# Layer stack with channel MLPs, grouped attention, linear scan and expert routing

A Trainium2 kernel in raw Bass, and a series of changes to it. Each change is traced through the code, then its result is given.

The kernel keeps the residual `xres` of 16 sequences, each 512 tokens of 128 features, in SBUF and runs one layer after another over it. Each layer is built from `nc.Block`s with one program per engine, and the MLP and scan layers go through the sequences in 8 turns of `W` = 2, with up to four stages (`ahead`, `head`, `middle`, `tail`) in flight. TensorE writes transposes and products into PSUM banks, ScalarE and VectorE copy or combine them into SBUF, GpSimd computes the norms' roots and, with ScalarE, the three-part bf16 splits, and the sync engine issues most of the printed DMAs. Raw semaphores with running counts order the engines: a producer adds one on completion (a DMA adds 16), and a consumer or the next writer waits for the count computed from its turn index.

## The inputs

The reference program's inputs, by name, type and shape:

~~~text
L0_attn_x: float32 [16, 512, 128]
L0_attn_Wq: float32 [128, 128]
L0_attn_Wk: float32 [128, 32]
L0_attn_Wv: float32 [128, 32]
L0_attn_Wo: float32 [128, 128]
L0_ffn_Win: float32 [128, 64]
L0_ffn_bin_: float32 [64]
L0_ffn_W1: float32 [64, 16]
L0_ffn_b1: float32 [64, 16]
L0_ffn_W2: float32 [64, 16]
L0_ffn_b2: float32 [64]
L0_ffn_Wout: float32 [64, 128]
L0_ffn_bout: float32 [128]
L1_attn_W_toP: float32 [128, 64]
L1_attn_W_U: float32 [128, 64, 4]
L1_attn_W_F: float32 [128, 64]
L1_attn_W_V: float32 [64, 4]
L1_attn_W_lam: float32 [64, 64]
L1_attn_B_mat: float32 [64, 64]
L1_attn_C_mat: float32 [64, 64]
L1_attn_W_fromP: float32 [64, 128]
L1_ffn_gate_w: float32 [8, 128]
L1_ffn_w1: float32 [8, 128, 512]
L1_ffn_w2: float32 [8, 512, 128]
~~~

## The kernel

This version passes the check below. Parts that the changes do not touch are left out, as marked.

~~~python
from contextlib import ExitStack
import concourse.bass as bass
from concourse import mybir
F32 = mybir.dt.float32
BF16 = mybir.dt.bfloat16
U32 = mybir.dt.uint32
F32R = mybir.dt.float32r
ALU = mybir.AluOpType
ACT = mybir.ActivationFunctionType
AX = mybir.AxisListType
P = 128
NB = 16
T = 512
D = 128
C = T // P
EPS = 1e-5
NH, NKV = 16, 4
HD = D // NH
GH = NH // NKV
SCALE = HD ** -0.5
PARTS = 3
KQ = PARTS * PARTS * HD
KM = KQ + 2
MASKED = -1.0e38
M = 64
INNER = 16
HT = M * INNER // P
HV = {"qkv": 5, "gate": 4}
E = 8
F = 512
FC = F // P
K = 2 * T // E
PR = 64
W = 2
TURNS = NB // W
PACK = [("ident", P), ("win2", P), ("bin2", 1), ("w1p", HT), ("b1p", HT), ("w2p", HT), ("b2p", 1), ("wout2", D), ("pairsum", P),
        ("mhalf", W * C), ("wu", M * 4), ("wtop", M), ("maskf", P), ("gw", E), ("rowbase", 1),
        ("wq", D), ("wqs", D), ("wk", NKV * HD), ("wks", NKV * HD), ("wv", NKV * HD), ("wo", D)]
PACK_LATE = [("cosq", T), ("sinq", T), ("iota", T)]
def load_constants(nc, w, sb, sem, xres, x_in):
# ... lines 41 to 55 left out
    with ExitStack() as tmp:
        t = lambda n, s, d: tmp.enter_context(nc.sbuf_tensor(n, s, d))
        wout2, w2p, b2p, pairsum, wu, wtop = (h[n] for n in ("wout2", "w2p", "b2p", "pairsum", "wu", "wtop"))
        b1w2 = t("b1w2", [P, HT], F32)
        csum = t("csum", [P, len(HV)], F32)
        wv4 = t("wv4", [P, M * 4], F32)
        ct = t("ct", [PR, PR], F32)
        cps = tmp.enter_context(nc.psum_tensor("cps", [P, 512], F32))
        small_in = sem("small_in")
        fold, fold_mm, cast = sem("fold"), sem("fold_mm"), sem("cast")
        loads = [
            packs[0], (h["yrow"][:], w["bout"].to_broadcast([P, D])), (wv4[:], w["wv4"].to_broadcast([P, M * 4])),
            (h["wtf"][:, M:P], w["wf"]), (h["wlam"][PR:P, :], w["wlam"]), (h["bmat"][:], w["bmat"]),
            (ct[:], w["ct"]), (h["wcw"][0:PR, :], w["wfromp"]), packs[1], (h["cosk"][:], w["cosk"]), (h["sink"][:], w["sink"]),
        ]
        with nc.Block() as block:
            @block.sync
            def _(sp):
                def load_x(i):
                    sp.dma_start(xres[:, i * W:(i + 1) * W, :].rearrange("p n (c d) -> p n c d", c=C),
                                 w["x"][i * W:(i + 1) * W].rearrange("n (c p) d -> p n c d", p=P)).then_inc(x_in[i], 16)
                load_x(0)
                for dst, src in loads:
                    sp.dma_start(dst, src).then_inc(small_in, 16)
                for i in range(1, TURNS):
                    load_x(i)
                sp.wait_ge(small_in, 16 * len(loads))
            @block.vector
            def _(dve):
                v = nc.vector
                dve.wait_ge(small_in, 16 * len(loads))
                v.tensor_copy(h["identb"][:], h["ident"][:])
                v.tensor_copy(h["maskb"][:], h["maskf"][:])
                v.tensor_scalar(h["nb1p"][:], h["b1p"][:], -1.0, None, ALU.mult)
# ... lines 90 to 96 left out
                v.tensor_scalar(h["yrow"][:], h["yrow"][:], 0.5, None, ALU.mult)
                v.tensor_tensor(b1w2[:], w2p[:], h["b1p"][:], ALU.mult).then_inc(fold, 1)
                dve.wait_ge(fold, 1)
                for x, made in enumerate(HV.values()):
                    part = v.tensor_reduce(csum[:, x:x + 1], b1w2[:, 0:made], AX.X, ALU.add)
                part.then_inc(fold, 1)
                dve.wait_ge(fold, 2)
                v.tensor_tensor(csum[:], csum[:], b2p[:].to_broadcast([P, len(HV)]), ALU.add).then_inc(fold, 1)
                v.tensor_tensor(wu[:], wu[:], wv4[:], ALU.mult).then_inc(fold, 1)
                dve.wait_ge(fold, 4)
                v.tensor_reduce(h["wtf"][:, 0:M], wu[:].rearrange("p (m a) -> p m a", a=4), AX.X, ALU.add).then_inc(fold, 1)
                dve.wait_ge(fold, 5)
                v.tensor_tensor(h["wtf"][:, 0:M], h["wtf"][:, 0:M], wtop[:], ALU.add)
                dve.wait_ge(fold_mm, 2)
                v.tensor_scalar(h["gbias"][:], cps[:, 0:len(HV)], 0.5, None, ALU.mult)
                v.tensor_copy(h["wcw"][PR:P, :], cps[PR:P, 128:256]).then_inc(cast, 1)
                dve.wait_ge(cast, 2)
            @block.tensor
            def _(pe):
                pe.wait_ge(small_in, 16 * len(loads))
                pe.wait_ge(fold, 3)
                pe.matmul(cps[:, 0:len(HV)], pairsum[:], csum[:], start=True, stop=True).then_inc(fold_mm, 1)
                pe.matmul(cps[PR:P, 128:256], ct[:], h["wcw"][0:PR, :], start=True, stop=True).then_inc(fold_mm, 1)
    return h
class Norm:
    def __init__(self, nc, name, sb, sem, h, xres):
# ... lines 123 to 152 left out
    def root(self, pool, i):
        pool.wait_ge(self.var_done, i + 1)
        pool.sem_inc(self.pool_turn, 1)
        self.nc.gpsimd.tensor_tensor(self.rstd[:], self.vare[:], self.h["mhalf"][:], ALU.pow).then_inc(self.rstd_done, 1)
    def root_and_shift(self, pool, i):
        self.root(pool, i)
        pool.wait_ge(self.rstd_done, i + 1)
        pool.sem_inc(self.pool_turn, 1)
        self.nc.gpsimd.tensor_tensor(self.shift[:], self.less[:], self.rstd[:], ALU.mult).then_inc(self.shift_done, 1)
    def apply_dve(self, dve, i, xhat_used):
        dve.wait_ge(self.rstd_done, i + 1)
        after(dve, xhat_used, i * W)
        dve.sem_inc(self.dve_turn, 1)
        for b in range(W):
            for c in range(C):
                j = b * C + c
                s = self.nc.vector.tensor_scalar(
                    self.xhat[b][:, c * D:(c + 1) * D], self.xres[:, i * W + b, c * D:(c + 1) * D],
                    self.mv[:, j, 0:1], self.rstd[:, j:j + 1], ALU.subtract, ALU.mult)
            s.then_inc(self.xhat_done, 1)
    def apply(self, act, i):
        act.wait_ge(self.shift_done, i + 1)
        for b in range(W):
            for c in range(C):
                j = b * C + c
                s = self.nc.scalar.activation(
                    self.xhat[b][:, c * D:(c + 1) * D], self.xres[:, i * W + b, c * D:(c + 1) * D],
                    ACT.Identity, bias=self.shift[:, j:j + 1], scale=self.rstd[:, j:j + 1])
            s.then_inc(self.xhat_done, 1)
def moments(dve, norm, i):
    norm.statistics(dve, i)
# ... lines 184 to 222 left out
def transpose_chunks(pe, out, src, ident):
    for c in range(C):
        last = pe.transpose(out[:, c * P:(c + 1) * P], src[:, c * P:(c + 1) * P], ident[:])
    return last
def after(eng, sem, value):
    if not (isinstance(value, int) and value <= 0):
        eng.wait_ge(sem, value)
def is_first(n):
    return isinstance(n, int) and n == 0
# ... lines 232 to 245 left out
def mlp_layer(nc, sem, h, xres, tail_kind, name, x_in=None, q_dram=None, k_dram=None, v_all=None,
# ... lines 247 to 250 left out
    with ExitStack() as tmp:
        t = lambda n, s, d: tmp.enter_context(nc.sbuf_tensor(f"{name}_{n}", s, d))
        s = lambda n: sem(f"{name}_{n}")
        bank = lambda n: tmp.enter_context(nc.psum_tensor(f"{name}_{n}_ps", [P, T], F32))
# ... lines 255 to 271 left out
        if qkv:
            KR = NKV * HD
            TILES = [(f"q{b}", P) for b in range(W)] + [("k", W * KR)]
            NT = len(TILES)
            OUT = [16] * W + [16 * W * PARTS]
# ... lines 277 to 285 left out
            EARLY, LATE = range(NT), range(NT, NT + 2)
# ... lines 287 to 289 left out
        with nc.Block() as block:
            @block.sync
            def _(sp):
                if x_in is not None:
                    for i in range(TURNS):
                        sp.wait_ge(x_in[i], 16)
                        sp.sem_inc(x_loaded, 1)
                with sp.Fori(0, TURNS) as i:
                    if qkv:
                        for b in range(W):
                            sp.wait_ge(p3_done, i * NT + b + 1)
                            sp.dma_start(q_dram[i * W + b].rearrange("(j p) t -> p j t", p=P),
                                         rot[f"q{b}"]["parts"][:]).then_inc(parts_out[b], 16)
                        sp.wait_ge(p3_done, i * NT + NT)
                        for b in range(W):
                            for copy in range(PARTS):
                                sp.dma_start(k_dram[i * W + b].rearrange("(j c p) t -> c p j t", c=PARTS, p=KR)[copy],
                                             rot["k"]["parts"][b * KR:(b + 1) * KR]).then_inc(parts_out[W], 16)
                    else:
                        for b in range(W):
                            sp.wait_ge(norm2.xhat_done, i * W + b + 1)
                            sp.dma_start(xn_dram[bass.ds((i * W + b) * T, T), :].rearrange("(c p) d -> p c d", p=P),
                                         norm2.xhat[b][:].rearrange("p (c d) -> p c d", c=C)).then_inc(xn_out[b], 16)
                if qkv:
                    for x in range(NT):
                        sp.wait_ge(parts_out[x], OUT[x] * TURNS)
                else:
                    for b in range(W):
                        sp.wait_ge(xn_out[b], 16 * TURNS)
            @block.tensor
            def _(pe):
                def channels(i):
                    for j in range(HT):
                        for b in range(W):
                            if j < made:
                                pe.wait_ge(hid_done, (i * W + b) * made + j + 1 if qkv else i * W * made + j * W + b + 1)
                            else:
                                pe.wait_ge(hid_a_done, (i * W + b) * (HT - made) + j - made + 1)
                            mm = pe.matmul(g_ps[b * M:(b + 1) * M, :], h["w2d"][:, j, :], hid[b][j][:],
                                           start=(j == 0), stop=(j == HT - 1))
                            if b == W - 1:
                                mm.then_inc(hid_used, 1)
                def output(i, tail):
                    pe.wait_ge(g_read, i + 1)
# ... lines 334 to 339 left out
                        mm.then_inc(y_full, 1)
                def queries(i, b):
                    for j, wt in enumerate(("wq", "wqs")):
                        if b == 1 and j == 0:
                            after(pe, v_read, i)
                        if b == 0 and j == 0:
                            after(pe, rope_read, i * 2 * NT)
                            pe.wait_ge(x_added, min((i + 2) * W, NB) if isinstance(i, int) else (i + 2) * W)
                        pe.matmul(r_ps[2 * b + j][:], h[wt][:], xhat2_t[b][:], start=True, stop=True).then_inc(rope_full, 1)
                def keys(i):
                    for j, wt in enumerate(("wk", "wks")):
                        pe.wait_ge(rope_read, i * 2 * NT + j + 1)
                        for b in range(W):
                            mm = pe.matmul(r_ps[j][b * KR:(b + 1) * KR, :], h[wt][:], xhat2_t[b][:], start=True, stop=True)
                        mm.then_inc(rope_full, 1)
                def values(i):
                    pe.wait_ge(rope_read, i * 2 * NT + 3)
                    for b in range(W):
                        for c in range(C):
# ... lines 359 to 361 left out
                def turn_second(tail):
                    for b in range(W):
                        pe.wait_ge(norm2.xhat_done, tail * W + b + 1)
                        transpose_chunks(pe, xt2_ps[b], norm2.xhat[b], h["ident"]).then_inc(xt2_full, 1)
                def turn_first(head):
                    for b in range(W):
                        pe.wait_ge(norm1.xhat_done, head * W + b + 1)
                        transpose_chunks(pe, xt_ps[b], norm1.xhat[b], h["ident"]).then_inc(xt_full, 1)
                def project_in(head):
                    for b in range(W):
                        pe.wait_ge(xt_read, head * W + b + 1)
                        pe.matmul(s_ps[b][:], h["win2"][:], xhat_t[b][:], start=True, stop=True).then_inc(s_full, 1)
                def score(tail):
                    pe.wait_ge(xt2_read, tail * W + W)
                    for b in range(W):
                        gate.tensor(pe, tail, b, xhat2_t[b])
                def turn_qkv(ahead, head, middle, tail):
# ... lines 379 to 388 left out
                    if tail is not None:
                        pe.wait_ge(xt2_read, tail * W + W)
                        queries(tail, 0)
                    if head is not None:
# ... lines 393 to 416 left out
            def _(act):
                a = nc.scalar
                def split(tail, steps):
                    for x in steps:
                        if x < NT:
                            r = rot[TILES[x][0]]
                            act.wait_ge(full_done, tail * NT + x + 1)
                            a.activation(r["parts"][:, 0, :], r["a"][:], ACT.Copy).then_inc(p1_done, 1)
                        if 1 <= x <= NT:
                            r = rot[TILES[x - 1][0]]
                            act.wait_ge(r1_done, tail * NT + x)
                            a.activation(r["parts"][:, 1, :], r["b"][:], ACT.Copy).then_inc(p2_done, 1)
                def turn(ahead, head, middle, tail):
                    if middle is not None:
                        act.wait_ge(hid_used, (middle + 1) * HT)
                        a.activation(g_t[:], g_ps[:], ACT.Identity, bias=gbias).then_inc(g_read, 1)
                    if qkv and tail is not None:
                        copy_second(tail)
                        if not is_first(tail):
                            split(tail - 1, EARLY[W:])
                    if head is not None:
                        for b in range(W):
                            act.wait_ge(xt_full, head * W + b + 1)
                            a.activation(xhat_t[b][:], xt_ps[b][:], ACT.Copy).then_inc(xt_read, 1)
                    if qkv and tail is not None and not is_first(tail):
                        split(tail - 1, LATE)
                    if head is not None:
                        for b in range(W):
                            act.wait_ge(s_full, head * W + b + 1)
                            a.activation(s_in[b][:], s_ps[b][:], ACT.Identity, bias=h["bin2"][:]).then_inc(s_read, 1)
                        for b in range(W):
                            act.wait_ge(s_read, head * W + b + 1)
                            for j in range(made, HT):
                                a.activation(hid[b][j][:], s_in[b][:], ACT.Relu, bias=h["b1p"][:, j:j + 1],
                                             scale=h["w1p"][:, j:j + 1]).then_inc(hid_a_done, 1)
                    if not qkv and tail is not None:
                        copy_second(tail)
                    if middle is not None:
                        if not qkv:
                            for b in range(W):
                                after(act, xn_out[b], middle * 16)
                        norm2.apply(act, middle)
                    if qkv and tail is not None:
                        split(tail, EARLY[:W])
                    if qkv and ahead is not None:
                        norm1.apply(act, ahead)
                def copy_second(tail):
                    for b in range(W):
                        act.wait_ge(xt2_full, tail * W + b + 1)
                        a.activation(xhat2_t[b][:], xt2_ps[b][:], ACT.Copy).then_inc(xt2_read, 1)
                pipeline(act, turn)
                if qkv:
# ... lines 469 to 473 left out
            def _(pool):
                g = nc.gpsimd
                def split(tail, steps):
                    for x in steps:
                        if x < NT:
                            r = rot[TILES[x][0]]
                            pool.wait_ge(rope_read, (tail * NT + x) * 2 + 2)
                            pool.sem_inc(pool_turn, 1)
                            g.tensor_tensor(r["a"][:], r["a"][:], r["b"][:], ALU.add).then_inc(full_done, 1)
                        if 1 <= x <= NT:
                            r = rot[TILES[x - 1][0]]
                            pool.wait_ge(full_done, tail * NT + x)
                            pool.wait_ge(p1_done, tail * NT + x)
                            pool.sem_inc(pool_turn, 1)
                            g.tensor_tensor(r["b"][:], r["a"][:], r["parts"][:, 0, :], ALU.subtract).then_inc(r1_done, 1)
                        if x >= 2:
                            r = rot[TILES[x - 2][0]]
                            pool.wait_ge(r1_done, tail * NT + x - 1)
                            pool.wait_ge(p2_done, tail * NT + x - 1)
                            pool.sem_inc(pool_turn, 1)
                            g.tensor_tensor(r["parts"][:, 2, :], r["b"][:], r["parts"][:, 1, :], ALU.subtract).then_inc(p3_done, 1)
                def turn(ahead, head, middle, tail):
                    if head is not None:
                        pool.wait_ge(norm1.xhat_done, (head + 1) * W)
                        pool.sem_inc(bias_turn, 1)
                        for b in range(W):
                            x = xres[:, head * W + b, :].rearrange("p (c d) -> p c d", c=C)
                            bias = g.tensor_tensor(x, x, h["yrow"][:].unsqueeze(1).to_broadcast([P, C, D]), ALU.add)
                        bias.then_inc(bias_added, 1)
                    if qkv and tail is not None and not is_first(tail):
                        split(tail - 1, LATE)
                    if ahead is not None:
                        if qkv:
                            norm1.root_and_shift(pool, ahead)
                        else:
                            norm1.root(pool, ahead)
                    if middle is not None:
                        norm2.root_and_shift(pool, middle)
                    if qkv and tail is not None:
                        split(tail, EARLY)
                pipeline(pool, turn)
                if qkv:
                    split(TURNS - 1, LATE)
            @block.vector
            def _(dve):
                v = nc.vector
                def hidden(i, *parts):
                    for j in range(made):
                        for b in parts:
                            dve.wait_ge(s_read, i * W + b + 1)
                            after(dve, hid_used, (i - 1) * HT + j + 1)
                            v.tensor_scalar(hid[b][j][:], s_in[b][:], h["w1p"][:, j:j + 1], h["nb1p"][:, j:j + 1],
                                            ALU.mult, ALU.max).then_inc(hid_done, 1)
                def rope(i, x):
                    n, rows = TILES[x]
                    after(dve, parts_out[x], i * OUT[x])
                    for j, (dst, tab) in enumerate((("a", "cos"), ("b", "sin"))):
                        dve.wait_ge(rope_full, (i * NT + x) * 2 + j + 1)
                        v.tensor_tensor(rot[n][dst][:], r_ps[(2 * x + j) % 4][0:rows, :], h[tab + n[0]][:], ALU.mult).then_inc(rope_read, 1)
                def turn(ahead, head, middle, tail):
                    if ahead is not None:
                        if x_in is not None:
                            dve.wait_ge(x_loaded, ahead + 1)
                        moments(dve, norm1, ahead)
                    if middle is not None:
                        dve.wait_ge(bias_added, middle + 1)
                        for b in range(W):
                            dve.wait_ge(y_full, middle * W + b + 1)
                            v.tensor_tensor(xres[:, middle * W + b, :], y_ps[b][:], xres[:, middle * W + b, :], ALU.add).then_inc(x_added, 1)
                        dve.wait_ge(x_added, middle * W + W)
                        moments(dve, norm2, middle)
                    if not qkv and head is not None:
                        hidden(head, *range(W))
                    for x in range(NT if qkv else 0):
                        if tail is not None:
                            rope(tail, x)
                        if head is not None and x < W:
                            hidden(head, x)
                    if qkv and tail is not None:
                        dve.wait_ge(v_full, tail + 1)
                        v.tensor_copy(v_all[:, bass.ds(tail * W, W), :],
                                      r_ps[2][:, 0:W * C * KR].rearrange("p (b x) -> p b x", b=W)).then_inc(v_read, 1)
                    if not qkv and tail is not None and not is_first(tail):
                        gate.keep(dve, tail - 1)
                    if not qkv and ahead is not None:
                        norm1.apply_dve(dve, ahead, xt_full)
                pipeline(dve, turn)
                if not qkv:
                    gate.keep(dve, TURNS - 1)
                    gate.softmax(dve)
LA = 3
X_TILES = [[(0, j, 0)] for j in range(GH)] + [[(1, j, 0), (3, j, 384)] for j in range(GH)] + \
          [[(2, 2 * i, 0), (2, 2 * i + 1, 256)] for i in range(GH // 2)]
NX = len(X_TILES)
S_TILES = [(3, (0, 1), 512), (3, (2, 3), 512), (2, (0, 1), 512), (2, (2, 3), 512), (1, (0, 1, 2, 3), 256), (0, (0, 1, 2, 3), 128)]
NS = len(S_TILES)
S_BEFORE = {0: 0, 2: 1, 3: 2, 5: 3, 7: 4, 8: 5}
NG = NKV // 2
DEN = 2 * HD
WEIGH_AT, ROWS_AT, MISC_AT = 2, 3, 7
def attention(nc, sem, h, xres, q_dram, k_dram, v_all):
    m_dram = nc.dram_tensor("row_max", [2, 2, NH * C, P], BF16, kind="Internal").ap()
    with ExitStack() as tmp:
        t = lambda n, s, d: tmp.enter_context(nc.sbuf_tensor(f"at_{n}", s, d))
        ps = lambda n, s, d: tmp.enter_context(nc.psum_tensor(f"at_{n}_ps", s, d))
# ... lines 579 to 617 left out
        FIRST, LAST = (0, 0, 0), (NB - 1, 1, NB // 2 - 1)
        def use(n, g, rows):
            if is_first(n):
                return LA - 1 + g + (0 if rows else 1)
            if isinstance(n, int) and n == NB - 1 and g > 1:
                return n * 2 * NKV - 1 + 2 + g
            return n * 2 * NKV - 1 + 2 * g + (0 if rows else 1)
        with nc.Block() as block:
# ... lines 626 to 658 left out
            def _(pe):
# ... lines 660 to 696 left out
                def turn_output(n, p, at):
                    pe.wait_ge(o_copied, n * NG + p + 1)
                    pe.wait_ge(misc_read, at)
                    transpose_chunks(pe, misc, o_t[p], h["ident"]).then_inc(misc_full, 1)
                def turn_normal(at):
                    pe.wait_ge(misc_read, at)
# ... lines 703 to 747 left out
            def _(act):
                a = nc.scalar
                def copy_rows(n, g, at):
                    act.wait_ge(misc_full, at + 1)
                    after(act, m2_done, n * NKV + g - 1)
                    a.activation(m_row[g % 2][:], misc[0:GH * C, 0:P], ACT.Copy).then_inc(misc_read, 1)
                def copy_output(n, p):
                    act.wait_ge(pv_done, n * NKV + (p + 1) * 2)
                    a.activation(o_t[p][:], o_ps[:], ACT.Copy).then_inc(o_copied, 1)
# ... lines 757 to 759 left out
                def step(n, u, r):
                    for g in range(NKV):
                        ahead_rows = later(n, u, r, g, LA - 1)
                        after(act, pv_done, n * NKV + g - 1)
                        for i in range(NX):
                            act.wait_ge(x_full, (n * NKV + g) * NX + i + 1)
                            a.activation(p_sb[g % 2][:, i, :], x_ps[i % 2][:], ACT.Exp, scale=SCALE).then_inc(x_read, 1)
                            if i == WEIGH_AT and g == 0 and not is_first(n):
                                copy_output(n - 1, 1)
                            elif i == WEIGH_AT and g == 2:
                                copy_output(n, 0)
                            if i == ROWS_AT + 1 and ahead_rows is not None:
                                copy_rows(ahead_rows[0], ahead_rows[3], use(n, g, True))
                            if i == MISC_AT + 1 and g == 1 and not is_first(n):
                                copy_normal(use(n, g, False))
                def first():
                    for g in range(LA - 1):
                        copy_rows(0, g, g)
                def flush():
# ... lines 779 to 831 left out
            def _(dve):
                v = nc.vector
                def maxima(n, u, r, g, k):
# ... lines 835 to 837 left out
                    v.tensor_reduce(negmax[u][:, h0:h0 + len(heads), c],
                                    s_ps[k % 2][:, 0:len(heads) * pitch].rearrange("p (j w) -> p j w", w=pitch)[:, :, 0:w],
                                    AX.X, ALU.max, negate=True).then_inc(s_read, 1)
                def normalise(n, p, at):
                    dve.wait_ge(misc_full, at + 1)
# ... lines 843 to 884 left out
    def _(sp):
        for x, hi, lo, w, into in tiles:
            sp.dma_start(x, w).then_inc(into, 16)
    @block.scalar
    def _(act):
        for x, hi, lo, w, into in tiles:
            act.wait_ge(into, 16)
            nc.scalar.activation(hi, x, ACT.Copy).then_inc(hi_done, 1)
    @block.gpsimd
    def _(pool):
        for n, (x, hi, lo, w, into) in enumerate(tiles):
            pool.wait_ge(hi_done, n + 1)
            nc.gpsimd.tensor_tensor(lo, x, hi.bitcast(F32), ALU.subtract).then_inc(lo_done, 1)
        pool.wait_ge(lo_done, len(tiles))
def choose_tokens(nc, sb, sem, h, probs, name, weights=None):
# ... lines 900 to 902 left out
    with ExitStack() as tmp:
        t = lambda n, s, d: tmp.enter_context(nc.sbuf_tensor(f"{name}_{n}", s, d))
# ... lines 905 to 909 left out
        pps = tmp.enter_context(nc.psum_tensor(f"{name}_pps", [P, T], F32))
        tps = [tmp.enter_context(nc.psum_tensor(f"{name}_tps{j}", [P, P], F32)) for j in range(3)]
# ... lines 912 to 917 left out
            def _(pe):
                for c in range(C):
                    tr = pe.transpose(pps[:, c * P:(c + 1) * P], probs[:, c, :], h["ident"][:])
                tr.then_inc(turned, 1)
                pe.wait_ge(numbers, 2)
                for j, src in enumerate((foundf, foundg, vals)):
                    tr = pe.transpose(tps[j][:], src[:], h["ident"][:])
                tr.then_inc(turned, 1)
            @block.vector
            def _(dve):
                v = nc.vector
                dve.wait_ge(turned, 1)
                v.tensor_copy(left[:], pps[:]).then_inc(copied, 1)
                dve.wait_ge(copied, 1)
                for r in range(K // 8):
                    eight = slice(r * 8, r * 8 + 8)
                    if r:
                        dve.wait_ge(removed, r)
                    v.max(vals[:, eight], left[:]).then_inc(top, 1)
                    dve.wait_ge(top, r + 1)
                    v.max_index(found[:, eight], vals[:, eight], left[:]).then_inc(indexed, 1)
                    v.match_replace(left[:], vals[:, eight], left[:], -1.0).then_inc(removed, 1)
                dve.wait_ge(indexed, K // 8)
                v.tensor_copy(foundf[:], found[:]).then_inc(numbers, 1)
                dve.wait_ge(numbers, 1)
                v.tensor_scalar(foundg[:], foundf[:], h["rowbase"][:], None, ALU.add).then_inc(numbers, 1)
                dve.wait_ge(turned, 2)
                v.tensor_copy(local[:], tps[0][:]).then_inc(tables, 1)
                v.tensor_copy(rows[:], tps[1][:]).then_inc(tables, 1)
                v.tensor_scalar(weight[:], tps[2][:], 0.5, None, ALU.mult).then_inc(tables, 1)
                dve.wait_ge(tables, 3)
    return local, rows, weight
def experts_layer(nc, sem, h, xres, xn_dram, probs, name, out, weights=None):
    U = 2
    S = E
    TU = NB // U
    HC = FC // 2
    N = U * K
    with ExitStack() as tmp:
        t = lambda n, s, d: tmp.enter_context(nc.sbuf_tensor(f"{name}_{n}", s, d))
        ps = lambda n, s: tmp.enter_context(nc.psum_tensor(f"{name}_{n}_ps", s, F32))
        s = lambda n: sem(f"{name}_{n}")
        two = lambda n, sh, d=F32R: [t(f"{n}{j}", sh, d) for j in range(2)]
        local, rows, weight = choose_tokens(nc, lambda n, sh, d: tmp.enter_context(nc.sbuf_tensor(n, sh, d)), sem, h, probs, name, weights)
# ... lines 962 to 1003 left out
        SUMS_AT = S + 3
        TURN_AT = [SUMS_AT + 2 + u for u in range(U)]
# ... lines 1006 to 1011 left out
            def _(pool):
                def gather(i):
                    for k in range(S):
                        after(pool, t_full, (i - 1) * S + k + 1)
                        pool.sem_inc(pool_turn, 1)
                        of_turn = rows[:, bass.ds(i * U * E, U * E)].rearrange("p (u e) -> p e u", u=U)
                        nc.gpsimd.tensor_copy(row_c[k][:], of_turn[:, k]).then_inc(rows_done, 1)
                        pool.wait_ge(rows_done, i * S + k + 1)
                        pool.sem_inc(pool_turn, 1)
                        for u in range(U):
                            nc.gpsimd.indirect_dma_start(
                                out=x_in[k][u][:], out_offset=None, in_=xn_dram,
                                in_offset=bass.IndirectOffsetOnAxis(ap=row_c[k][:, u:u + 1], axis=0)).then_inc(gathered[k][u], 16)
                gather(0)
                with pool.Fori(0, TU - 1) as r:
                    gather(r + 1)
# ... lines 1028 to 1081 left out
            def _(act):
                a = nc.scalar
                def split_x(i, k, q):
                    act.wait_ge(t_full, q + 1)
                    a.activation(x_hi[k % 2][:], t_ps[:], ACT.Copy).then_inc(xh_done, 1)
                def gelu(i, k, q):
                    for half in range(2):
                        act.wait_ge(h_full, q * 2 + half + 1)
                        after(act, hl_done, (q - 1) * 2 + half + 1)
                        a.activation(hid[half][:], h_ps[half][:], ACT.Gelu)
                        a.activation(hid_hi[k % 2][:, half * HC:(half + 1) * HC, :], h_ps[half][:], ACT.Gelu).then_inc(gelu_done, 1)
                def copy_y(i, k, q):
                    act.wait_ge(yt_full, q + 1)
                    a.activation(y_t[k % 2][:], yt_ps[:], ACT.Copy).then_inc(yt_read, 1)
                def weigh(i, k, q):
                    act.wait_ge(y_full, q + 1)
                    act.wait_ge(cols_done, q * 2 + 2)
                    for u in range(U):
                        y = a.activation(y_hi[k % 2][:, u, :], y_ps[:, u, :], ACT.Copy, scale=wgt_c[k % 2][:, u:u + 1])
                    y.then_inc(yh_done, 1)
                def slot(i, k):
                    run(i, k, (0, split_x), (1, gelu), (2, copy_y), (3, weigh))
                    turn = turn_at(i, k, SUMS_AT)
                    if turn is not None:
                        act.wait_ge(returned, turn * S + S)
                        for u in range(U):
                            a.activation(acc_sb[u][:], acc[u][:], ACT.Copy).then_inc(acc_read, 1)
                slots(act, slot)
# ... lines 1110 to 1146 left out
            def _(sp):
                if out is not None:
                    with sp.Fori(0, NB) as n:
                        sp.wait_ge(x_added, n + 1)
                        sp.dma_start(out[n].rearrange("(c p) d -> p c d", p=P), xres[:, n, :].rearrange("p (c d) -> p c d", c=C)).then_inc(stored, 16)
                    sp.wait_ge(stored, 16 * NB)
def scan_layer(nc, sem, h, xres, xn_dram, probs):
    with ExitStack() as tmp:
        t = lambda n, s, d: tmp.enter_context(nc.sbuf_tensor(f"sc_{n}", s, d))
        s = lambda n: sem(f"sc_{n}")
        bank = lambda n: tmp.enter_context(nc.psum_tensor(f"sc_{n}_ps", [P, T], F32))
# ... lines 1158 to 1171 left out
        with nc.Block() as block:
            @block.sync
            def _(sp):
                with sp.Fori(0, TURNS) as i:
                    for b in range(W):
                        sp.wait_ge(norm2.xhat_done, i * W + b + 1)
                        sp.dma_start(xn_dram[bass.ds((i * W + b) * T, T), :].rearrange("(c p) d -> p c d", p=P),
                                     norm2.xhat[b][:].rearrange("p (c d) -> p c d", c=C)).then_inc(xn_out[b], 16)
                for b in range(W):
                    sp.wait_ge(xn_out[b], 16 * TURNS)
            @block.tensor
            def _(pe):
                def turn(ahead, head, middle, tail):
                    if head is not None:
                        for b in range(W):
                            pe.wait_ge(norm1.xhat_done, head * W + b + 1)
                            if tail is not None and not is_first(tail):
                                pe.wait_ge(xt2_read, tail * W - W + b + 1)
                            transpose_chunks(pe, xt_ps[b], norm1.xhat[b], h["ident"]).then_inc(xt_full, 1)
                    if middle is not None:
                        for b in range(W):
                            pe.wait_ge(tf_read, middle * W + b + 1)
                            after(pe, x_added, (middle - 1) * W + b + 1)
                            pe.sem_inc(pe_turn, 1)
                            pe.matmul(tf_ps[b][lo, :], h["wlam"][lo, :], fg[b][lo, :], start=True, stop=True).then_inc(lam_full, 1)
                            pe.matmul(y_ps[b][lo, :], h["bmat"][:], ts[middle % 2][b][0:PR, :], start=True, stop=True).then_inc(u_full, 1)
                    if head is not None:
                        for b in range(W):
                            pe.wait_ge(xt_read, head * W + b + 1)
                            if middle is not None:
                                pe.wait_ge(lam_done, middle * W + b + 1)
                            pe.matmul(tf_ps[b][:], h["wtf"][:], xhat_t[b][:], start=True, stop=True).then_inc(tf_full, 1)
                    if tail is not None and not is_first(tail):
                        score(tail - 1)
                    if middle is not None:
                        for b in range(W):
                            pe.wait_ge(scanned, middle * W + b + 1)
                            for c in range(C):
                                mm = pe.matmul(y_ps[b][:, c * P:(c + 1) * P], ts[middle % 2][b][:, c * P:(c + 1) * P], h["wcw"][:], start=True, stop=True)
                            mm.then_inc(y_full, 1)
                    if tail is not None:
                        for b in range(W):
                            pe.wait_ge(norm2.xhat_done, tail * W + b + 1)
                            transpose_chunks(pe, xt_ps[b], norm2.xhat[b], h["ident"]).then_inc(xt2_full, 1)
                def score(tail):
                    pe.wait_ge(xt2_read, tail * W + W)
                    for b in range(W):
                        gate.tensor(pe, tail, b, xhat2_t[b])
                unrolled(turn)
                score(TURNS - 1)
            @block.scalar
            def _(act):
                a = nc.scalar
                def turn(ahead, head, middle, tail):
                    if head is not None:
                        for b in range(W):
                            act.wait_ge(xt_full, head * W + b + 1)
                            a.activation(xhat_t[b][:], xt_ps[b][:], ACT.Copy).then_inc(xt_read, 1)
                    if middle is not None:
                        for b in range(W):
                            act.wait_ge(lam_full, middle * W + b + 1)
                            a.activation(lam[b][lo, :], tf_ps[b][lo, :], ACT.Sigmoid).then_inc(lam_done, 1)
                    if tail is not None:
                        for b in range(W):
                            after(act, xn_out[b], tail * 16)
                        norm2.apply(act, tail)
                    if head is not None:
                        for b in range(W):
                            act.wait_ge(tf_full, head * W + b + 1)
                            a.activation(ts[head % 2][b][0:PR, :], tf_ps[b][0:PR, :], ACT.Copy)
                            a.activation(fg[b][lo, :], tf_ps[b][lo, :], ACT.Sigmoid).then_inc(tf_read, 1)
                    if tail is not None:
                        for b in range(W):
                            act.wait_ge(xt2_full, tail * W + b + 1)
                            a.activation(xhat2_t[b][:], xt_ps[b][:], ACT.Copy).then_inc(xt2_read, 1)
                unrolled(turn)
                gate.scalar(act)
            @block.gpsimd
            def _(pool):
                def turn(ahead, head, middle, tail):
                    if tail is not None:
                        norm2.root_and_shift(pool, tail)
                    if ahead is not None:
                        norm1.root(pool, ahead)
                unrolled(turn)
            @block.vector
            def _(dve):
                v = nc.vector
                def turn(ahead, head, middle, tail):
                    if middle is not None:
                        for b in range(W):
                            dve.wait_ge(u_full, middle * W + b + 1)
                            dve.wait_ge(lam_done, middle * W + b + 1)
                            v.tensor_tensor_scan(ts[middle % 2][b][lo, :], lam[b][lo, :], y_ps[b][lo, :], 0.0, ALU.mult, ALU.add).then_inc(scanned, 1)
                    if ahead is not None:
                        moments(dve, norm1, ahead)
                    if tail is not None and not is_first(tail):
                        gate.keep(dve, tail - 1)
                    if middle is not None:
                        for b in range(W):
                            dve.wait_ge(y_full, middle * W + b + 1)
                            v.tensor_tensor(xres[:, middle * W + b, :], y_ps[b][:], xres[:, middle * W + b, :], ALU.add).then_inc(x_added, 1)
                        dve.wait_ge(x_added, middle * W + W)
                        moments(dve, norm2, middle)
                    if ahead is not None:
                        norm1.apply_dve(dve, ahead, xt_full)
                unrolled(turn)
                gate.keep(dve, TURNS - 1)
                gate.softmax(dve)
def program(nc, w, out):
    with ExitStack() as ctx:
        sb = lambda n, s, d: ctx.enter_context(nc.sbuf_tensor(n, s, d))
        sem = lambda n: ctx.enter_context(nc.semaphore(n))
        dram = lambda n, s, d: nc.dram_tensor(n, s, d, kind="Internal").ap()
# ... lines 1286 to 1293 left out
        def layer(build, *args, **kw):
            sems = []
            def sem(n):
                sems.append(nc.alloc_semaphore(name=n))
                return sems[-1]
# ... lines 1299 to 1309 left out
_OUTS = [((16, 512, 128), 'float32')]
def layouts(i):
# ... lines 1312 to 1340 left out
    w["cosk"], w["sink"] = (np.tile(np.repeat(x, NKV, 0), (W, 1)) for x in (cos, sin))
    at = np.arange(P)
    w["ident"] = np.eye(P, dtype=f32)
    w["pairsum"] = np.tile(np.eye(M, dtype=f32), (2, 2))
# ... lines 1345 to 1352 left out
def kernel(**inputs):
# ... lines 1354 to 1359 left out
    for name, a in layouts(inputs).items():
        arrays[f"in_{name}_dram"] = a
        w[name] = nc.dram_tensor(f"in_{name}_dram", a.shape, _mybir.dt.from_np(a.dtype), kind="ExternalInput").ap()
    outs = [nc.dram_tensor(f"out_{i}_dram", s, _mybir.dt.from_np(_np.dtype(d)), kind="ExternalOutput").ap()
# ... lines 1364 to 1368 left out
~~~

## The check

Each version is built for the chip and then run in the instruction-level simulator with its race detector on. The run must end, and the outputs must be finite and agree with the reference within bounds. A version can fail by a data race (a PSUM bank conflict among them), a semaphore race, a deadlock, NaN or inf, wrong values, a read of memory that it has not written, or a refusal by the build. The simulator fills memory that was never written with NaN and refuses most reads of bytes that still belong to an earlier tile.

## Change 1, to the kernel above

~~~diff
--- before.py
+++ after.py
@@ -61,6 +61,9 @@
         wv4 = t("wv4", [P, M * 4], F32)
         ct = t("ct", [PR, PR], F32)
         cps = tmp.enter_context(nc.psum_tensor("cps", [P, 512], F32))
+        zero = t("zero", [P, T], BF16)
+        idle_ps = [tmp.enter_context(nc.psum_tensor(f"idle{j}", [P, T], F32)) for j in range(4)]
+        zeroed = sem("zeroed")
         small_in = sem("small_in")
         fold, fold_mm, cast = sem("fold"), sem("fold_mm"), sem("cast")
         loads = [
@@ -80,6 +83,9 @@
                 for i in range(1, TURNS):
                     load_x(i)
                 sp.wait_ge(small_in, 16 * len(loads))
+            @block.gpsimd
+            def _(pool):
+                nc.gpsimd.memset(zero[:], 0.0).then_inc(zeroed, 1)
             @block.vector
             def _(dve):
                 v = nc.vector
@@ -113,6 +119,12 @@
                 dve.wait_ge(cast, 2)
             @block.tensor
             def _(pe):
+                pe.wait_ge(zeroed, 1)
+                for n in (T, P, M):
+                    for rows in ([slice(0, P)], [slice(0, 50)], [slice(0, 50), slice(M, M + 50)]):
+                        for k in range(8):
+                            at = rows[k % len(rows)]
+                            pe.matmul(idle_ps[k % 4][:, 0:n], zero[at, 0:P], zero[at, 0:n], start=True, stop=True)
                 pe.wait_ge(small_in, 16 * len(loads))
                 pe.wait_ge(fold, 3)
                 pe.matmul(cps[:, 0:len(HV)], pairsum[:], csum[:], start=True, stop=True).then_inc(fold_mm, 1)
~~~

Before the constants fold, the change zeroes a new `zero` tile on GpSimd and issues untimed matmuls on full or 50-row slices of it into four `idle_ps` banks chosen by `k % 4`. Two things are to be checked: whether matmuls on different row tiles never write one `idle_ps` bank at the same time, and whether `zeroed` orders the memset before every read of `zero`.

Each `idle_ps` tile is `[P, T]` of F32, 2 KiB per partition, so it fills one bank. In the third `rows` list, even `k` takes rows 0-49 and odd `k` takes rows 64-113; `k % 4` puts the even ones in banks 0 and 2 and the odd ones in 1 and 3, which is clean within that list. The list before it, `[slice(0, 50)]`, takes rows 0-49 for every `k` and writes all four banks. Its `k` = 5 matmul writes `idle_ps[1]` from the row tile at 0. Four matmuls later the third list's `k` = 1 writes `idle_ps[1]` from the row tile at 64, in the same 64-row tiling, and no wait stands between. The Trainium skill's page "PSUM — Partial Sum Buffer" states that such writes to one bank and quadrant collide and that software must order them.

The memset covers all of `zero` and raises `zeroed` on completion, and `pe.wait_ge(zeroed, 1)` precedes the first matmul. That place holds; the two row tiles race on the bank of `idle_ps[1]`.

Verdict: it fails with a data race.

Result: the version failed with a data race.

~~~text
PsumBankConflict: PSUM bank conflict (core 0): PE WRITE(idle1) and the earlier PE WRITE(idle1) both use PSUM bank 2, partitions 0-31, and nothing orders them: the earlier instruction is PE instruction #14 and engine PE is only synchronized with PE instructions through #0. PSUM collision: two Tensor Engine matmuls from different row tiles (stationary operands at SBUF partitions 0 and 64, tiling mode 64x128) write the same PSUM bank quadrant (partitions 0-127 and 0-127) without ordering. The PE array runs different row tiles of one tiling mode concurrently; on trn2 this is NRT error 1004 (PSUM_COLLISION) at 4 or more fp32 columns per matmul and silently wrong sums at 1-2 columns. Order the two with a semaphore wait, or put them on different banks. (neuron-cc's scheduler fences such pairs, in a pass concourse does not run; Tile serializes the accesses to each PSUM bank.)
[cut]
~~~

## Change 2, to the kernel above

~~~diff
--- before.py
+++ after.py
@@ -764,12 +764,13 @@
                         for i in range(NX):
                             act.wait_ge(x_full, (n * NKV + g) * NX + i + 1)
                             a.activation(p_sb[g % 2][:, i, :], x_ps[i % 2][:], ACT.Exp, scale=SCALE).then_inc(x_read, 1)
-                            if i == WEIGH_AT and g == 0 and not is_first(n):
-                                copy_output(n - 1, 1)
-                            elif i == WEIGH_AT and g == 2:
-                                copy_output(n, 0)
-                            if i == ROWS_AT + 1 and ahead_rows is not None:
-                                copy_rows(ahead_rows[0], ahead_rows[3], use(n, g, True))
+                            if i == ROWS_AT + 1:
+                                if ahead_rows is not None:
+                                    copy_rows(ahead_rows[0], ahead_rows[3], use(n, g, True))
+                                if g == 0 and not is_first(n):
+                                    copy_output(n - 1, 1)
+                                elif g == 2:
+                                    copy_output(n, 0)
                             if i == MISC_AT + 1 and g == 1 and not is_first(n):
                                 copy_normal(use(n, g, False))
                 def first():
@@ -1197,6 +1198,12 @@
                             pe.matmul(y_ps[b][lo, :], h["bmat"][:], ts[middle % 2][b][0:PR, :], start=True, stop=True).then_inc(u_full, 1)
                     if head is not None:
                         for b in range(W):
+                            pe.wait_ge(norm1.xhat_done, head * W + b + 1)
+                            if tail is not None and not is_first(tail):
+                                pe.wait_ge(xt2_read, tail * W - W + b + 1)
+                            transpose_chunks(pe, xt_ps[b], norm1.xhat[b], h["ident"]).then_inc(xt_full, 1)
+                    if head is not None:
+                        for b in range(W):
                             pe.wait_ge(xt_read, head * W + b + 1)
                             if middle is not None:
                                 pe.wait_ge(lam_done, middle * W + b + 1)
@@ -1223,14 +1230,14 @@
             def _(act):
                 a = nc.scalar
                 def turn(ahead, head, middle, tail):
+                    if middle is not None:
+                        for b in range(W):
+                            act.wait_ge(lam_full, middle * W + b + 1)
+                            a.activation(lam[b][lo, :], tf_ps[b][lo, :], ACT.Sigmoid).then_inc(lam_done, 1)
                     if head is not None:
                         for b in range(W):
                             act.wait_ge(xt_full, head * W + b + 1)
                             a.activation(xhat_t[b][:], xt_ps[b][:], ACT.Copy).then_inc(xt_read, 1)
-                    if middle is not None:
-                        for b in range(W):
-                            act.wait_ge(lam_full, middle * W + b + 1)
-                            a.activation(lam[b][lo, :], tf_ps[b][lo, :], ACT.Sigmoid).then_inc(lam_done, 1)
                     if tail is not None:
                         for b in range(W):
                             after(act, xn_out[b], tail * 16)
~~~

The change moves attention's `copy_output` behind `copy_rows`, adds a block of `transpose_chunks` into `xt_ps` after the scan layer's `lam_full` matmuls, and puts ScalarE's `lam` activations ahead of its `xhat_t` copies. Two things are to be checked: whether each write of `xt_ps` and count of `xt_full` matches one ScalarE read, and whether `copy_rows` can finish before `o_copied` is raised.

In a turn with a `head`, TensorE now runs the `transpose_chunks(pe, xt_ps[b], norm1.xhat[b], h["ident"])` loop twice, so `xt_full` gains 4 while ScalarE makes 2 reads. For head 0 the first pass raises `xt_full` to 1 and 2, and `act.wait_ge(xt_full, head * W + b + 1)` releases the read of `xt_ps[0]` at 1. The second pass waits for `norm1.xhat_done` and `xt2_read` at counts the first pass already met; in a turn with a `middle`, its block between them waits on `tf_read` and `x_added`, not on `xt_read`. The wait on `xt_read` stands further down, before the `h["wtf"]` matmuls. TensorE therefore rewrites `xt_ps[0]` while ScalarE may be reading it, two engines in one bank.

The counts are a second fault: head 1's wait for 3 is met by head 0's second pass. It needs a later head, so the conflict at head 0 comes first.

In attention, `copy_rows` waits on `misc_full` and `m2_done`, not `o_copied`, and for `n` from 1 to 14 `use(n, g, True)` is one below `use(n, g, False)`. The scan layer's `xt_ps` bank is what races.

Verdict: it fails with a data race.

Result: the version failed with a data race.

~~~text
PsumBankConflict: PSUM bank conflict (core 0): Activation READ(sc_xt0_ps) and the earlier PE WRITE(sc_xt0_ps) both use PSUM bank 0, partitions 0-31, and nothing orders them: the earlier instruction is PE instruction #7413 and engine Activation is only synchronized with PE instructions through #7405. Two engines may not access one 2048-byte PSUM bank within the same 32-partition quadrant at the same time, reads included and whether or not their bytes overlap (here partitions 0-127 on PE and 0-127 on Activation): the bank is one single-ported RAM per partition and the hardware does not arbitrate. On trn2 the NEFF runs to completion and NRT reports TRAINIUM_NC_ERROR_TYPE_PSUM_COLLISION (NRT_EXEC_COMPLETED_WITH_ERR, code 1004), a colliding read can return corrupted data and a colliding Activation or DVE write is mostly dropped; measured for every pairing of a PE write, an Activation read or write and a DVE read or write in one block, clean across quadrants and across banks. Order the two with a semaphore wait, or put them on different banks. (neuron-cc's scheduler fences such pairs, in a pass concourse does not run; Tile serializes the accesses to each PSUM bank.)
[cut]
~~~

## Change 3, to the kernel above

This one passes the check and is taken as given; later changes start from it.

~~~diff
--- before.py
+++ after.py
@@ -61,6 +61,9 @@
         wv4 = t("wv4", [P, M * 4], F32)
         ct = t("ct", [PR, PR], F32)
         cps = tmp.enter_context(nc.psum_tensor("cps", [P, 512], F32))
+        zero = t("zero", [P, T], BF16)
+        idle_ps = [tmp.enter_context(nc.psum_tensor(f"idle{j}", [P, T], F32)) for j in range(4)]
+        zeroed = sem("zeroed")
         small_in = sem("small_in")
         fold, fold_mm, cast = sem("fold"), sem("fold_mm"), sem("cast")
         loads = [
@@ -80,6 +83,9 @@
                 for i in range(1, TURNS):
                     load_x(i)
                 sp.wait_ge(small_in, 16 * len(loads))
+            @block.gpsimd
+            def _(pool):
+                nc.gpsimd.memset(zero[:], 0.0).then_inc(zeroed, 1)
             @block.vector
             def _(dve):
                 v = nc.vector
@@ -113,6 +119,12 @@
                 dve.wait_ge(cast, 2)
             @block.tensor
             def _(pe):
+                pe.wait_ge(zeroed, 1)
+                for n in (T, P, M):
+                    for rows in ([slice(0, P)], [slice(0, 50)], [slice(0, 50), slice(M, M + 50)]):
+                        for k in range(8):
+                            at = rows[k % len(rows)]
+                            pe.matmul(idle_ps[k % len(rows) * 2 + k // 2 % 2][:, 0:n], zero[at, 0:P], zero[at, 0:n], start=True, stop=True)
                 pe.wait_ge(small_in, 16 * len(loads))
                 pe.wait_ge(fold, 3)
                 pe.matmul(cps[:, 0:len(HV)], pairsum[:], csum[:], start=True, stop=True).then_inc(fold_mm, 1)
@@ -1223,14 +1235,14 @@
             def _(act):
                 a = nc.scalar
                 def turn(ahead, head, middle, tail):
+                    if middle is not None:
+                        for b in range(W):
+                            act.wait_ge(lam_full, middle * W + b + 1)
+                            a.activation(lam[b][lo, :], tf_ps[b][lo, :], ACT.Sigmoid).then_inc(lam_done, 1)
                     if head is not None:
                         for b in range(W):
                             act.wait_ge(xt_full, head * W + b + 1)
                             a.activation(xhat_t[b][:], xt_ps[b][:], ACT.Copy).then_inc(xt_read, 1)
-                    if middle is not None:
-                        for b in range(W):
-                            act.wait_ge(lam_full, middle * W + b + 1)
-                            a.activation(lam[b][lo, :], tf_ps[b][lo, :], ACT.Sigmoid).then_inc(lam_done, 1)
                     if tail is not None:
                         for b in range(W):
                             after(act, xn_out[b], tail * 16)
~~~

## Change 4, on top of change 3

~~~diff
--- before.py
+++ after.py
@@ -443,15 +443,13 @@
                         act.wait_ge(hid_used, (middle + 1) * HT)
                         a.activation(g_t[:], g_ps[:], ACT.Identity, bias=gbias).then_inc(g_read, 1)
                     if qkv and tail is not None:
+                        if not is_first(tail):
+                            split(tail - 1, LATE)
                         copy_second(tail)
-                        if not is_first(tail):
-                            split(tail - 1, EARLY[W:])
                     if head is not None:
                         for b in range(W):
                             act.wait_ge(xt_full, head * W + b + 1)
                             a.activation(xhat_t[b][:], xt_ps[b][:], ACT.Copy).then_inc(xt_read, 1)
-                    if qkv and tail is not None and not is_first(tail):
-                        split(tail - 1, LATE)
                     if head is not None:
                         for b in range(W):
                             act.wait_ge(s_full, head * W + b + 1)
@@ -461,6 +459,8 @@
                             for j in range(made, HT):
                                 a.activation(hid[b][j][:], s_in[b][:], ACT.Relu, bias=h["b1p"][:, j:j + 1],
                                              scale=h["w1p"][:, j:j + 1]).then_inc(hid_a_done, 1)
+                    if qkv and tail is not None:
+                        split(tail, EARLY[:W])
                     if not qkv and tail is not None:
                         copy_second(tail)
                     if middle is not None:
@@ -1235,14 +1235,14 @@
             def _(act):
                 a = nc.scalar
                 def turn(ahead, head, middle, tail):
+                    if head is not None:
+                        for b in range(W):
+                            act.wait_ge(xt_full, head * W + b + 1)
+                            a.activation(xhat_t[b][:], xt_ps[b][:], ACT.Copy).then_inc(xt_read, 1)
                     if middle is not None:
                         for b in range(W):
                             act.wait_ge(lam_full, middle * W + b + 1)
                             a.activation(lam[b][lo, :], tf_ps[b][lo, :], ACT.Sigmoid).then_inc(lam_done, 1)
-                    if head is not None:
-                        for b in range(W):
-                            act.wait_ge(xt_full, head * W + b + 1)
-                            a.activation(xhat_t[b][:], xt_ps[b][:], ACT.Copy).then_inc(xt_read, 1)
                     if tail is not None:
                         for b in range(W):
                             after(act, xn_out[b], tail * 16)
~~~

The change reorders ScalarE's `split` calls in `mlp_layer`, replacing the `EARLY[W:]` call with another `EARLY[:W]` call and moving `LATE` ahead of `copy_second`, and puts the scan layer's `xhat_t` copies first. Two things are to be checked: whether every tile's `parts` are written once per turn with matching `p1_done` counts, and whether the moved `full_done` and `r1_done` waits need no later ScalarE work.

`NT` is 3, so `EARLY[:W]` is steps 0 and 1 and `EARLY[W:]` was step 2, the first part of tile `k` and the second of `q1`. The new `split(tail, EARLY[:W])` after the `Relu` loop runs in the same turn as the old one after `norm2.apply`, so `q0` and `q1` get `parts[:, 0, :]` twice. At tail 0 the first call writes `q0`, then `q1`, then waits `r1_done` at 1, which orders the `q0` write through GpSimd's `p1_done` wait. `r1_done` at 2 would carry the `q1` write, but ScalarE has not waited for it. Before the second call ScalarE waits just `shift_done`, which GpSimd raises ahead of `split(tail, EARLY)`. So `q1`'s `parts` is written again with no semaphore ordering the two writes. Both carry the same values, so that pair alone would not harm a chip.

The moved waits need no later ScalarE work: `copy_second(tail)` precedes `full_done`, `p1_done` at 1 precedes `r1_done` at 1, and the `LATE` wait rests on `p1_done` raised a turn earlier. A second, harmful fault follows: the repeats push `p1_done` past 3, so GpSimd subtracts an unwritten `parts[:, 0, :]` of `k`. That sits in `LATE`, a turn later, so the double write is met first.

Verdict: it fails with a data race.

Result: the version failed with a data race.

~~~text
RaceCondition: Single-core race (core 0)
WRITE(m1_q1parts) without proper synchronization with prior op WRITE(m1_q1parts) which is Activation instruction #68, but this WRITE is only synchronized with Activation instructions through #67.
Prior Instruction I-911 : ACT Activation wait:S[m1_full_done]>=2 out=[dt.bfloat16@m1_q1parts_set:[[1536, 128], [1, 512]]] in=[dt.float32@m1_q1a_set:[[512, 128], [1, 512]], 0, 1, 0] func=ActivationFunctionType.Copy  update:S[m1_p1_done]++1
Current Instruction I-926 : ACT Activation wait:S[m1_full_done]>=2 out=[dt.bfloat16@m1_q1parts_set:[[1536, 128], [1, 512]]] in=[dt.float32@m1_q1a_set:[[512, 128], [1, 512]], 0, 1, 0] func=ActivationFunctionType.Copy  update:S[m1_p1_done]++1
~~~
